# A change to a kernel

A Trainium2 kernel in raw Bass. Each change is traced through the code before it is run; then its result is given, and at the end why.

## The inputs

From the reference program:

~~~python
kernel_name = 'mk_vit_tower_cls_d2_tok_img768_r4_ea8677'
~~~

The reference program's inputs, by name, type and shape:

~~~text
x: float32 [32, 3, 96, 96]
cls_tok: float32 [1, 1, 192]
L0_tok_W: float32 [768, 192]
L0_tok_b: float32 [192]
L0_tok_positions: float32 [1, 192, 14, 14]
L0_tok_cls_embedding: float32 [1, 1, 192]
L0_attn_A_w1: float32 [192, 384]
L0_attn_A_b1: float32 [384]
L0_attn_A_w2: float32 [384, 16]
L0_attn_A_b2: float32 [16]
L0_attn_B_w1: float32 [192, 384]
L0_attn_B_b1: float32 [384]
L0_attn_B_w2: float32 [384, 16]
L0_attn_B_b2: float32 [16]
L0_attn_C_w1: float32 [192, 384]
L0_attn_C_b1: float32 [384]
L0_attn_C_w2: float32 [384, 16]
L0_attn_C_b2: float32 [16]
L0_attn_d_w1: float32 [192, 192]
L0_attn_d_b1: float32 [192]
L0_attn_d_w2: float32 [192, 192]
L0_attn_d_b2: float32 [192]
L0_attn_D_param: float32 [192]
L0_attn_log_dt: float32 [192]
L0_ffn_Wr: float32 [8, 192]
L0_ffn_Wi: float32 [8, 768, 192]
L0_ffn_bi: float32 [8, 768]
L0_ffn_Wo: float32 [8, 192, 768]
L0_ffn_bo: float32 [8, 192]
L1_attn_down_W: float32 [192, 96]
L1_attn_down_b: float32 [96]
L1_attn_up_W: float32 [96, 192]
L1_attn_up_b: float32 [192]
L1_attn_f_in_W: float32 [96, 384]
L1_attn_f_conv_w: float32 [192, 4]
L1_attn_f_conv_b: float32 [192]
L1_attn_f_xproj_W: float32 [192, 56]
L1_attn_f_dt_W: float32 [24, 192]
L1_attn_f_dt_b: float32 [192]
L1_attn_f_A_log: float32 [192, 16]
L1_attn_f_D: float32 [192]
L1_attn_f_out_W: float32 [192, 96]
L1_attn_f_ln_g: float32 [96]
L1_attn_f_ln_b: float32 [96]
L1_attn_b_in_W: float32 [96, 384]
L1_attn_b_conv_w: float32 [192, 4]
L1_attn_b_conv_b: float32 [192]
L1_attn_b_xproj_W: float32 [192, 56]
L1_attn_b_dt_W: float32 [24, 192]
L1_attn_b_dt_b: float32 [192]
L1_attn_b_A_log: float32 [192, 16]
L1_attn_b_D: float32 [192]
L1_attn_b_out_W: float32 [192, 96]
L1_attn_b_ln_g: float32 [96]
L1_attn_b_ln_b: float32 [96]
L1_ffn_router_w: float32 [8, 192]
L1_ffn_router_b: float32 [8]
L1_ffn_expert_w: float32 [8, 192, 192]
L1_ffn_expert_b: float32 [8, 192]
~~~

## The kernel

This version passes the check below. Parts that the changes do not touch are left out, as marked.

~~~python
import numpy as np
import concourse.bass as bass
from concourse import mybir
from contextlib import ExitStack
BATCH, SEQ, D = 32, 38, 192
GROUPS = 4
IMG = BATCH // GROUPS
T = IMG * SEQ
HALF = T // 2
GRID = 6
NP = GRID * GRID
KP, PDIM = 6, 128
DM, DR = 128, 64
PK = T + HALF
# ... lines 15 to 17 left out
QB = 2
MAIN_BLOCKS, FEAT_BLOCKS = DM // FB, D // FB
REST_BLOCKS = FEAT_BLOCKS - MAIN_BLOCKS
QSTEPS = FEAT_BLOCKS // QB
SLOTS, AHEAD, EXPS = 4, 2, 3
# ... lines 23 to 28 left out
STARTS = (0, 101, 202)
# ... lines 30 to 35 stand in the diff
assert BLOCKS % 3 == 0
SCATTERS = 16 * (2 * TILES + 1)
M_CHAIN = 17
NBLK = 128
# ... lines 40 to 71 left out
    def __init__(self, sem, per_group, start=0):
        self.sem, self.per_group, self.start = sem, per_group, start
    def after(self, g, k):
        return g * self.per_group + (self.start + k)
# ... lines 76 to 79 left out
def vit_tower(nc, x_p, c128a, c64a, c128, c64, ex_m, ex_r, ex_b, out_m, out_r):
    fp32, bf16, i32, u32 = mybir.dt.float32, mybir.dt.bfloat16, mybir.dt.int32, mybir.dt.uint32
    ALU, ACT, AX = mybir.AluOpType, mybir.ActivationFunctionType, mybir.AxisListType
    with ExitStack() as ctx:
        def sb(name, shape, dt=fp32):
            return ctx.enter_context(nc.sbuf_tensor(name, shape, dt))
        def sem(name):
            return ctx.enter_context(nc.semaphore(name))
        def sig(name, per_group):
            return Signal(sem(name), per_group)
# ... lines 90 to 93 left out
        eps_col = sb("eps_col", [128, 1])
# ... lines 95 to 105 left out
        def cm(name, a=0, b=None, p=128, p0=0):
            buf, (at, width) = (CMA, ATA[name]) if name in ATA else (CM, AT[name])
            return buf[p0:p, at + a:at + (width if b is None else b)]
        def cr(name, a=0, b=None):
            buf, (at, width) = (CRA, ATRA[name]) if name in ATRA else (CR, ATR[name])
            return buf[:, at + a:at + (width if b is None else b)]
        def halves(name, of=None):
            get = cm if of is None else of
            return (get(name, 0, 128), get(name, 192, 320), get(name, 128, 256))
        ones_tw = sb("ones_tw", [TW, TW])
        P, M, Q = Stage(), Stage(), Stage()
# ... lines 117 to 130 left out
        def gate_buffers(s, name):
            s.LWK = sb(name + "_LW", [128, T])
            s.LW = s.LWK[0:EXPERTS, :]
# ... lines 134 to 141 stand in the diff
            s.OM = sb(name + "_OM", [128, PK])
            s.WV = sb(name + "_WV", [128, PK])
            s.TM = sb(name + "_TM", [128, PK])
# ... lines 145 to 148 left out
        M.Cm, M.Cr, M.VE, M.RS, M.SQm, M.SQr, M.SQrK = Q.Cm, Q.Cr, Q.VE, Q.RS, Q.SQm, Q.SQr, Q.SQrK
        gate_buffers(M, "m")
        gate_buffers(Q, "q")
        M.ACCK = sb("m_ACC", [128, TILES * D + DR])
        M.ACC = M.ACCK[:, 0:TILES * D].rearrange("p (t n) -> p t n", t=TILES)
# ... lines 154 to 157 left out
        HID = sb("HID", [128, 10, T])
        HIDrK = sb("HIDr", [128, T])
# ... lines 160 to 179 left out
        XT = sb("XT", [128, 3, 2, 128])
# ... lines 181 to 190 stand in the diff
        GA = xp[0:TW, :, :].rearrange("p k t -> p (k t)")[:, 0:2 * TILES * D].rearrange("p (t k n) -> p t k n", k=2, n=D)
# ... lines 192 to 205 left out
        L.Cm, L.Cr, L.VE, L.RS, L.SQm, L.SQr, L.Xm, L.Xr = P.Cm, P.Cr, P.VE, P.RS, P.SQm, P.SQr, M.Xm, M.Xr
        L.Hm, L.Hr, L.HrK, L.XrK, L.SQrK = P.Hm, P.Hr, P.HrK, M.XrK, P.SQrK
        HBm, HBr = HID[:, 0, :], HID[0:DR, 1, :]
# ... lines 209 to 216 stand in the diff
        outs_d = nc.dram_tensor("outs_d", [BLOCKS * 128, D], fp32, kind="Internal").ap()
        gates_d = nc.dram_tensor("gates_d", [EXPERTS, T], fp32, kind="Internal").ap()
        rows_d = nc.dram_tensor("rows_d", [2, 2, D, T], fp32, kind="Internal").ap()
# ... lines 220 to 250 left out
        M.acc_started, M.back_T = sig("m_acc_started", 1), sig("m_back_T", 1)
        Q.gates_ready, Q.gates_T, Q.gates_T_ready = (sig("q_" + x, 1) for x in ("gates_ready", "gates_T", "gates_T_ready"))
        P.w_ready, Q.w_ready, base_ready = sig("p_w_ready", 1), sig("q_w_ready", 2), sig("base_ready", 1)
# ... lines 254 to 256 left out
        P.rows_written, rows_written = both_passes("rows_written", 96)
        P.landed, landed = zip(*(both_passes(f"landed{i}", 32 * QSTEPS // SLOTS) for i in range(SLOTS)))
        (P.b_times_w, b_times_w), (P.decay_ready, decay_ready) = (both_passes(x, QSTEPS) for x in ("b_times_w", "decay_ready"))
        P.scanned, q_scanned = both_passes("q_scanned", QSTEPS)
        P.product, q_product = both_passes("q_product", QSTEPS)
        P.summed, q_summed = both_passes("q_summed", QSTEPS)
        b_mm, c_mm, c_copied, y_taken = sig("b_mm", 2), sig("c_mm", 2), sig("c_copied", 2), sig("y_taken", 2)
        P.residual, M.residual, Q.residual = sig("p_residual", 1), sig("m_residual", 1), sig("q_residual", 1)
        P.chain, M.chain, Q.chain = sig("p_chain", 1), sig("m_chain", M_CHAIN), sig("q_chain", 19)
        PREP.chain, NORM.chain = sig("prep_chain", 10), sig("norm_chain", 2)
        P.work = P
        hb_copied = sig("hb_copied", 1)
        xtok_mm, xtok_copied = sig("xtok_mm", 2), sig("xtok_copied", 2)
# ... lines 270 to 277 left out
        hid_mm, hid_ready = sig("hid_mm", 11), sig("hid_ready", 11)
# ... lines 279 to 285 stand in the diff
        bott_mm, bott_ready = sig("bott_mm", 1), sig("bott_ready", 1)
# ... lines 287 to 309 left out
        def follows(p):
            return None if p is None or p + 1 == GROUPS else p + 1
# ... lines 312 to 345 left out
        def _(sp):
# ... lines 347 to 363 left out
            def fill_slot(k, c, slot, signal):
                for kind, ring in enumerate((dAq, BBq)):
                    rows, per, j = rows_d[k, kind, 0:DM, :], MAIN_BLOCKS, c * QB
                    if j >= MAIN_BLOCKS:
                        rows, per, j = rows_d[k, kind, DM:D, :], REST_BLOCKS, j - MAIN_BLOCKS
                    rows = rows.rearrange("(i j) t -> i j t", j=per)[:, j:j + QB, :].rearrange("i j t -> i (j t)")
# ... lines 370 to 375 left out
            def first(s, p, m):
                if s is not None:
                    sp.wait_ge(P.rows_written.sem, P.rows_written.after(s, 96))
                for c in range(QSTEPS):
                    if c == 5:
# ... lines 381 to 383 left out
                            sp.dma_start(h_rd[m], M.Hr[:, :]).then_inc(h_stored.sem, 16)
# ... lines 385 to 391 stand in the diff
                    if s == 0 and c >= SLOTS:
# ... lines 393 to 458 left out
            def read_rows(g, k, c):
                n, slot = k * QSTEPS + c, c % SLOTS
# ... lines 461 to 504 left out
        def _(pool):
# ... lines 506 to 511 left out
            nc.gpsimd.memset(eps_col[:, :], EPS).then_inc(prep_pool, 1)
            nc.gpsimd.memset(WXR[:, :, :], 0.0).then_inc(prep_pool, 1)
            def decay_step(s, c):
# ... lines 515 to 529 stand in the diff
                                            XTOK[0:TW, t, :], None).then_inc(scattered.sem, 16)
# ... lines 531 to 597 left out
                        gate_inputs(tail, n - MIX_FROM)
# ... lines 599 to 613 stand in the diff
                act.wait_ge(s.ln_centred.sem, s.ln_centred.after(g, 2 * li + 1))
                nc.scalar.activation(s.SQm, s.Cm[:, :], ACT.Square).then_inc(s.ln_squares.sem, 1)
# ... lines 616 to 633 stand in the diff
                        act.wait_ge(s.ln_var.sem, s.ln_var.after(g, 1))
                        log_of(s, 128, bank, s.ln_log)
# ... lines 636 to 638 left out
            def logits(s, g, bank, bias):
                act.wait_ge(s.logits_mm.sem, s.logits_mm.after(g, 1))
                kw = {} if bias is None else {"bias": bias}
# ... lines 642 to 663 stand in the diff
                nc.scalar.activation(DT24, PS[0:RANK, Z_BANK, 0:T], ACT.Copy).then_inc(dt24_ready.sem, 1)
            def raw_steps(g, k):
                d = "fb"[k]
                act.wait_ge(c_mm.sem, c_mm.after(g, k + 1))
                nc.scalar.activation(DIRS[k].Cw, PS[:, X_BANK, 0:T], ACT.Copy).then_inc(c_copied.sem, 1)
                act.wait_ge(dt_mm.sem, dt_mm.after(g, k + 1))
                for h, cols in enumerate(MAIN_REST):
                    nc.scalar.activation(DIRS[k].DL[:, cols], PS[:, Z_BANK, cols], ACT.Identity, bias=cm(d + "dtb", h, h + 1))
                    last = nc.scalar.activation(DIRS[k].TM[:, cols], PS[:, Z_BANK, cols], ACT.Abs, bias=cm(d + "dtb", h, h + 1))
                last.then_inc(dt_raw.sem, 1)
            def step_logs(g, k, out):
# ... lines 675 to 680 stand in the diff
                    log_of(Q, BN, AFTER_BANK[out[1] - 1], bn_log)
                if g is not None:
# ... lines 683 to 688 stand in the diff
            def q_decay(g, k, c):
                slot = c % SLOTS
# ... lines 691 to 696 stand in the diff
# ... lines 697 to 702 left out
            def p_decay(g, c):
# ... lines 704 to 713 stand in the diff
                act.wait_ge(out_mm.sem, out_mm.after(g, k + 1))
                nc.scalar.activation(DIRS[k].YT, PS[0:BN, AFTER_BANK[k], 0:T], ACT.Copy).then_inc(out_copied.sem, 1)
# ... lines 716 to 718 left out
            def delta(s, p):
# ... lines 720 to 726 stand in the diff
                    if s is not None and n + AHEAD < QSTEPS:
# ... lines 728 to 769 stand in the diff
                        nc.scalar.activation(XTOK[0:TW, 0:2, :], PS[0:TW, MEAN_BANK, 0:2 * D].rearrange("p (t n) -> p t n", n=D), ACT.Copy).then_inc(xtok_copied.sem, 1)
                        act.wait_ge(xtok_mm.sem, xtok_mm.after(m, 2))
                        nc.scalar.activation(XTOK[0:TW, 2, :], PS[0:TW, MEAN_BANK, 0:D], ACT.Copy).then_inc(xtok_copied.sem, 1)
            first_pass(act, first)
            def gelus(i, p):
# ... lines 775 to 777 left out
                for h in range(2):
# ... lines 779 to 784 stand in the diff
# ... lines 785 to 812 left out
            def part_b(g, tail, nxt):
                for n in range(QSTEPS):
# ... lines 815 to 837 left out
                    if tail is not None:
                        if n == 3:
                            logits(Q, tail, Q_BANK, cm("er_b", p=EXPERTS))
                            nc.scalar.activation(Q.XrK[DR:128, :], Q.Xr, ACT.Copy).then_inc(x_doubled.sem, 1)
# ... lines 842 to 847 stand in the diff
# ... lines 848 to 852 left out
        def _(dve):
# ... lines 854 to 864 left out
            links = {}
# ... lines 866 to 869 left out
            def centre(s, src, g, li, bank):
                dve.wait_ge(s.ln_mean.sem, s.ln_mean.after(g, li + 1))
                nc.vector.tensor_tensor(s.Cm[:, :], src.Hm[:, :], PS[:, bank, 0:T], ALU.subtract).then_inc(s.ln_centred.sem, 1)
                nc.vector.tensor_tensor(s.Cr[:, :], src.Hr[:, :], PS[0:DR, bank, 0:T], ALU.subtract).then_inc(s.ln_centred.sem, 1)
            def scale(s, g, li):
                dve.wait_ge(s.ln_rstd.sem, s.ln_rstd.after(g, li + 1))
                nc.vector.tensor_tensor(s.Xm[:, :], s.Cm[:, :], s.RS[:, :], ALU.mult)
                nc.vector.tensor_tensor(s.Xr[:, :], s.Cr[:, :], s.RS[0:DR, :], ALU.mult).then_inc(s.ln_x.sem, 1)
# ... lines 878 to 915 left out
            def route(g):
                (L, q, oh1, oh2, pos, pair), (m1, m2, gap, ratio, den, inv, w2, rk) = gate_views(M)
                kw1, kw2 = (KEEP[:, :, 2 * EXPERTS + j] for j in range(2))
                dve.wait_ge(M.ratio_ready.sem, M.ratio_ready.after(g, 1))
                link(M, g, nc.vector.tensor_scalar(den, ratio, 1.0, None, ALU.add))
                link(M, g, nc.vector.reciprocal(kw1, den))
                nc.vector.tensor_tensor(kw2, ratio, kw1, ALU.mult)
# ... lines 923 to 934 left out
            def gates_rows(s, g, bank):
                dve.wait_ge(s.gates_T.sem, s.gates_T.after(g, 1))
                nc.vector.tensor_copy(s.LW, PS[0:EXPERTS, bank, 0:T]).then_inc(s.gates_T_ready.sem, 1)
# ... lines 938 to 940 left out
            def first_b_product(g, c):
                slot = c % SLOTS
# ... lines 943 to 949 stand in the diff
                if c == 0:
# ... lines 951 to 960 stand in the diff
                nc.vector.tensor_tensor_scan(flat(STq[:, c % 2], False), flat(dAq[:, slot], False),
                                             flat(BBq[:, slot], False), 0.0, ALU.mult, ALU.add).then_inc(P.scanned.sem, 1)
            def b_product(g, k, c):
                slot = c % SLOTS
                if c == 0:
                    dve.wait_ge(b_mm.sem, b_mm.after(g, k + 1))
                dve.wait_ge(landed[slot].sem, landed[slot].after(g, 32 * landings(k, c)))
                nc.vector.tensor_tensor(BBq[:, slot], BBq[:, slot], PS[:, BW_BANK[k], 0:T].unsqueeze(1).broadcast_to([128, QB, T]),
                                        ALU.mult).then_inc(b_times_w.sem, 1)
            def direction_step(g, k, c):
                n, slot, back = k * QSTEPS + c, c % SLOTS, k == 1
# ... lines 972 to 975 left out
                dve.wait_ge(b_times_w.sem, b_times_w.after(g, n + 1))
                dve.wait_ge(decay_ready.sem, decay_ready.after(g, n + 1))
                if n >= 2 or not is_first(g):
                    dve.wait_ge(q_product.sem, q_product.after(g, n - 1))
# ... lines 980 to 985 stand in the diff
                    nc.vector.tensor_copy(hv[:, :, 0:2], cm(cls, p=rows).unsqueeze(1).broadcast_to([rows, IMG, 2]))
                    dve.wait_ge(tok_mm.sem, tok_mm.after(g, k + 1))
                    last = nc.vector.tensor_tensor(hv[:, :, 2:SEQ],
                                                   PS[0:rows, bank, 0:IMG * NP].rearrange("p (b t) -> p b t", t=NP),
                                                   pos[:, :].unsqueeze(1).broadcast_to([rows, IMG, NP]), ALU.add)
                last.then_inc(P.residual.sem, 1)
                dve.wait_ge(P.residual.sem, P.residual.after(g, 1))
            def first_scan_input(g):
                dve.wait_ge(delta_ready.sem, delta_ready.after(g, 1))
                dve.wait_ge(packed_x.sem, packed_x.after(g, 1))
                link(P, g, nc.vector.tensor_scalar(P.OM[:, :], P.DL[:, :], -1.0, 1.0, ALU.mult, ALU.add))
                for h, cols in enumerate(MAIN_REST):
                    nc.vector.scalar_tensor_tensor(P.WV[:, cols], P.OM[:, cols], dt0[:, h:h + 1], P.UP[:, cols], ALU.mult, ALU.mult)
                nc.vector.memset(seqs(P.DL[:, :])[:, :, 0:1], 0.0).then_inc(P.w_ready.sem, 1)
                for rows, cols, toks, feats in PARTS:
                    x, h, D0 = (P.Xm, P.Hm, cm("D0", 0, 1)) if feats.start == 0 else (P.Xr, P.Hr, cm("D0", 1, 2, p=DR))
                    last = nc.vector.scalar_tensor_tensor(BASE[g % 2][rows, cols], x[:, toks], D0, h[:, toks], ALU.mult, ALU.add)
                last.then_inc(base_ready.sem, 1)
# ... lines 1004 to 1042 left out
            def output_norm(g, k):
# ... lines 1044 to 1047 left out
                nc.vector.tensor_scalar(YS[:, k, :], Q.Cm[0:BN, :], cm(d + "lng", 0, 1, p=BN), cm(d + "lng", 1, 2, p=BN),
                                        ALU.mult, ALU.add).then_inc(bn_done.sem, 1)
            def first(s, p, m):
                links[M], links[P] = 0, 0
                for n in range(QSTEPS):
                    if s is not None:
                        first_step(s, n)
# ... lines 1055 to 1084 stand in the diff
            dve.wait_ge(table, 1)
# ... lines 1086 to 1091 left out
            used, blocks, start, delta, end, last_b = (counts[:, j, :] for j in range(6))
            which, expert, before, place, place2 = (block_f[:, j, :] for j in range(5))
# ... lines 1094 to 1246 left out
        def _(pe):
# ... lines 1248 to 1250 left out
            def mm(out, lhsT, rhs, first, last):
                return nc.tensor.matmul(out, lhsT, rhs, start=first, stop=last)
            def both(out, s, wm, wr):
                mm(out, wm, s.Xm[:, :], True, False)
                return mm(out, wr, s.XrK[:, :], False, True)
            def mean(s, src, g, li, bank):
                mm(PS[:, bank, 0:T], ones_d[:, :], src.Hm[:, :], True, False)
                mm(PS[:, bank, 0:T], ones_d[:, :], src.HrK[:, :], False, True).then_inc(s.ln_mean.sem, 1)
            def variance(s, g, li, bank):
                pe.wait_ge(s.ln_squares.sem, s.ln_squares.after(g, 2 * li + 2))
                mm(PS[:, bank, 0:T], ones_d[:, :], s.SQm, True, False)
                mm(PS[:, bank, 0:T], ones_d[:, :], s.SQrK[:, :], False, True).then_inc(s.ln_var.sem, 1)
# ... lines 1263 to 1271 stand in the diff
                    last = mm(PS[:, bank, 0:T], cm("m2_w", k * NBLK, (k + 1) * NBLK), HID[:, k, :], j == 0, j == 2)
                return last
            def logits(s, g, bank, wm, wr):
                pe.wait_ge(s.ln_x.sem, s.ln_x.after(g, s.ln_x.per_group))
                both(PS[:, bank, 0:T], s, wm, wr).then_inc(s.logits_mm.sem, 1)
# ... lines 1277 to 1341 left out
                mm(PS[0:BN, AFTER_BANK[k], 0:T], ones_bn[:, :], DIRS[k].YT, True, True).then_inc(bn_mean.sem, 1)
# ... lines 1343 to 1351 stand in the diff
                    else:
                        at = FEAT_BLOCKS - 1 - j
                        mm(PS[:, bank, T:PK], cm("gsumr", DR + at, DR + at + 128), x[:, 0:HALF], j == MAIN_BLOCKS, False)
                        last = mm(PS[:, bank, T:PK], cm("gsumr", at, at + 128), x[:, HALF:T], False, j == FEAT_BLOCKS - 1)
                return last
            def first_sum(g, c):
# ... lines 1358 to 1370 stand in the diff
                    mm(PS[0:TW, MEAN_BANK, col:col + DM], M.Xm[:, a:a + TW], cm("ident"), True, True)
                    last = mm(PS[0:TW, MEAN_BANK, col + DM:col + D], M.XrK[:, a:a + TW], cm("ident", 0, DR), True, True)
                last.then_inc(xtok_mm.sem, 1)
# ... lines 1374 to 1381 left out
            def patch_products(g, k):
                lo = (0, DM)[k]
# ... lines 1384 to 1460 stand in the diff
                pe.wait_ge(s_block[p], 16 * i + 16)
# ... lines 1462 to 1612 left out
    I = {k: np.asarray(v) for k, v in inp.items()}
# ... lines 1614 to 1707 left out
def kernel(**inputs):
# ... lines 1709 to 1713 left out
    out_m = nc.dram_tensor("out_m", (GROUPS, DM, T), mybir.dt.float32, kind="ExternalOutput").ap()
    out_r = nc.dram_tensor("out_r", (GROUPS, DR, T), mybir.dt.float32, kind="ExternalOutput").ap()
    vit_tower(nc, *args, out_m, out_r)
    got = run_bass_kernel_spmd(nc, [arrays], core_ids=[0]).results[0]
    both = np.concatenate([got["out_m"], got["out_r"]], axis=1).reshape(GROUPS, D, IMG, SEQ)
    return np.ascontiguousarray(both.transpose(0, 2, 3, 1).reshape(BATCH, SEQ, D))
~~~

## The check

Each version is built for the chip and then run in the instruction-level simulator with its race detector on. The run must end, and the outputs must be finite and agree with the reference within bounds. A version can fail by a data race, a semaphore race, a deadlock, NaN or inf, wrong values, a read of memory that it has not written, or a refusal by the build. The simulator fills memory that was never written with NaN and refuses most reads of bytes that still belong to an earlier tile.

## Change 1, to the kernel above

~~~diff
--- before.py
+++ after.py
@@ -30,6 +30,7 @@
 EPS = 1e-5
 A_MIN, A_MAX = 1e-13, 3e22
 RESTART = 1e16
+LN_AND_EXP = 6
 PAIRS = GROUPS * TILES * TW * 2
 CAP_BLOCKS = -(-GROUPS * TILES * TW // 128)
 BLOCKS = (PAIRS + EXPERTS * 127) // 128
@@ -134,8 +135,9 @@
             s.gateK = sb(name + "_gate", [128, 12 * TILES * EXPERTS])
             s.gate = s.gateK[:, 0:8 * TILES * EXPERTS].rearrange("p (j t e) -> p j t e", j=8, t=TILES)
             s.gs = sb(name + "_gs", [128, 8, TILES])
+        VK = sb("V", [NBLK, 2 * T])
+        P.V, Q.V = VK[:, 0:T], VK[:, T:2 * T]
         def scan_buffers(s, name):
-            s.V = sb(name + "_V", [NBLK, T])
             s.R = sb(name + "_R", [NBLK, T])
             s.DL = sb(name + "_DL", [128, PK])
             s.UP = sb(name + "_UP", [128, PK])
@@ -181,10 +183,11 @@
         dAq, BBq = (x[:, :].rearrange("p (a b t) -> p a b t", a=SLOTS, b=QB) for x in (dAK, BBK))
         EXq = aP[:, :, :, :].rearrange("p a n k -> p (a n k)")[:, 0:EXPS * QB * T].rearrange("p (a b t) -> p a b t", a=EXPS, b=QB)
         PRq = PRK[:, :].rearrange("p (a b t) -> p a b t", a=2, b=QB)
+        PR3 = (PRq[:, 0], PRq[:, 1], VK[:, :].rearrange("p (b t) -> p b t", b=QB))
         STq = STK[:, :].rearrange("p (a b t) -> p a b t", a=2, b=QB)
         passed = BBK[0:TW, 0:2 * BLOCKS * EXPERTS].rearrange("p (a b e) -> p a b e", a=2, e=EXPERTS)
         BASE = (Q.UP, Q.TM)
-        AS, CS = (P.R, Q.R), (P.V, Q.V)
+        AS = (P.R, Q.R)
         HX = HID[:, :, :].rearrange("p j t -> p (j t)")[:, 0:3 * FT * 128].rearrange("p (b f t) -> p b f t", f=FT, t=128)
         XB, YB = (xp[:, :, :].rearrange("p k t -> p (k t)")[:, j * 3 * D:(j + 1) * 3 * D].rearrange("p (b n) -> p b n", n=D)
                   for j in range(2))
@@ -209,8 +212,11 @@
         PS = ctx.enter_context(nc.psum_tensor("PS", [128, 8, 512], fp32))
         Y_BANK = (3, 0)
         MEAN_BANK, ROUTE_BANK = 4, 7
+        B1_BANK, C1_BANK = 1, 2
         HIDDEN_ORDER = (9, 10, 0, 1, 2, 3, 4, 5, 6, 7, 8)
         HIDDEN_BANKS = (5, 6)
+        def hidden_bank(g, i):
+            return (HIDDEN_BANKS + (Y_BANK[g % 2],))[i % 3]
         X_BANK, Z_BANK, L_BANK, Q_BANK, QR_BANK = 6, 5, 5, 7, 4
         AFTER_BANK, BW_BANK = Y_BANK, (1, 2)
         slots_d = nc.dram_tensor("slots_d", [EXPERTS * CAP_BLOCKS * 128, D], fp32, kind="Internal").ap()
@@ -279,7 +285,7 @@
         a_mm, b1_mm, c1_mm = sig("a_mm", 1), sig("b1_mm", 1), sig("c1_mm", 1)
         a_ready, b1_ready, c1_ready = sig("a_ready", 1), sig("b1_ready", 1), sig("c1_ready", 1)
         delta_mm, delta_ready, packed_x = sig("delta_mm", 1), sig("delta_ready", 1), sig("packed_x", 1)
-        ap_ready, b_times_a = sig("ap_ready", QSTEPS), sig("b_times_a", QSTEPS)
+        ap_ready, c_times_a = sig("ap_ready", QSTEPS), sig("c_times_a", QSTEPS)
         gates_out, gates_in = sig("gates_out", 16), sig("gates_in", 48)
         x_doubled, x_gated, mix_mm = sig("x_doubled", 1), sig("x_gated", MIX_PARTS), sig("mix_mm", 1)
         shift_ready, shift_exp = sig("shift_ready", 1), sig("shift_exp", 1)
@@ -385,7 +391,7 @@
                         if follows(p) is not None:
                             sp.wait_ge(tok_mm.sem, tok_mm.after(p, 2))
                             sp.dma_start(xp[:, :, :], x_p[p + 1]).then_inc(s_x, 16)
-                    if c == QSTEPS - 1 and p is not None:
+                    if c == 9 and p is not None:
                         write_first_rows(p)
                     if s is not None:
                         read_first_rows(s, c)
@@ -515,15 +521,12 @@
                 slot = c % SLOTS
                 pool.wait_ge(P.landed[slot].sem, P.landed[slot].after(s, 32 * landings(0, c)))
                 pool.wait_ge(P.decay_ready.sem, P.decay_ready.after(s, c + 1))
-                nc.gpsimd.tensor_tensor(dAq[:, slot], dAq[:, slot], EXq[:, c % EXPS], ALU.mult).then_inc(ap_ready.sem, 1)
+                now, before = dAq[:, slot].rearrange("p b t -> p (b t)"), EXq[:, c % EXPS].rearrange("p b t -> p (b t)")
+                nc.gpsimd.tensor_tensor(now[:, 1:], now[:, 1:], before[:, 0:QB * T - 1], ALU.mult).then_inc(ap_ready.sem, 1)
             def first_product(s, c):
-                if c == 0:
-                    pool.wait_ge(c1_ready.sem, c1_ready.after(s, 1))
+                pool.wait_ge(c_times_a.sem, c_times_a.after(s, c + 1))
                 pool.wait_ge(P.scanned.sem, P.scanned.after(s, c + 1))
-                if s or c >= 2:
-                    pool.wait_ge(P.summed.sem, P.summed.after(s, c - 1))
-                nc.gpsimd.tensor_tensor(PRq[:, c % 2], STq[:, c % 2], CS[s % 2][:, :].unsqueeze(1).broadcast_to([128, QB, T]),
-                                        ALU.mult).then_inc(P.product.sem, 1)
+                nc.gpsimd.tensor_tensor(PR3[c % 3], PR3[c % 3], STq[:, c % 2], ALU.mult).then_inc(P.product.sem, 1)
             def scatter(m, t):
                 for k in range(2):
                     pool.indirect_dma_start(slots_d[:, :], bass.IndirectOffsetOnAxis(slot_u[:, t, k:k + 1], 0),
@@ -599,15 +602,25 @@
             second_pass(pool, part_a, part_b)
         @block.scalar
         def _(act):
+            tables = [None]
+            def ln_and_exp():
+                if tables[0] != LN_AND_EXP:
+                    tables[0] = LN_AND_EXP
+                    act.add_instruction(mybir.InstLoadActFuncSet(name=nc.get_next_instruction_name(), engine=mybir.EngineType.Activation,
+                                                                 act_func_set_id=LN_AND_EXP))
+            ln_and_exp()
             act.wait_ge(s_const[0], 64)
             act.wait_ge(prep_pool, 1)
+            ln_and_exp()
             nc.scalar.activation(dt0[:, :], cm("log_dt"), ACT.Exp)
+            ln_and_exp()
             nc.scalar.activation(neg_dtq[:, :], cm("log_dtq"), ACT.Exp).then_inc(prep_act, 1)
             act.wait_ge(prep_act, 1)
             nc.scalar.mul(neg_dtq[:, :], neg_dtq[:, :], -1.0)
             nc.scalar.activation(posb_m[:, :], cm("posm"), ACT.Identity, bias=cm("tok_b", 0, 1))
             nc.scalar.activation(posb_r[:, :], cm("posr", p=DR), ACT.Identity, bias=cm("tok_b", 1, 2, p=DR)).then_inc(prep_act, 1)
             act.wait_ge(negA_bounded, 1)
+            ln_and_exp()
             nc.scalar.activation(negA[:, :], negA[:, :], ACT.Exp).then_inc(prep_act, 1)
             act.wait_ge(prep_act, 4)
             def squares(s, g, li):
@@ -616,18 +629,16 @@
                 act.wait_ge(s.ln_centred.sem, s.ln_centred.after(g, 2 * li + 2))
                 nc.scalar.activation(s.SQr, s.Cr[:, :], ACT.Square).then_inc(s.ln_squares.sem, 1)
             def log_of(s, rows, bank, log):
+                ln_and_exp()
                 nc.scalar.activation(s.VE[0:rows, :], PS[0:rows, bank, 0:T], ACT.Ln, bias=eps_col[0:rows, :]).then_inc(log.sem, 1)
             def power_of(s, rows, log, rstd, g, k):
                 act.wait_ge(log.sem, log.after(g, k))
+                ln_and_exp()
                 nc.scalar.activation(s.RS[0:rows, :], s.VE[0:rows, :], ACT.Exp, scale=-0.5).then_inc(rstd.sem, 1)
-            def both_rstd(p, m):
-                parts = [(s, g, bank) for s, g, bank in ((M, m, ROUTE_BANK), (P, p, MEAN_BANK)) if g is not None]
-                for s, g, bank in parts:
-                    act.wait_ge(s.ln_var.sem, s.ln_var.after(g, 1))
-                    nc.scalar.activation(s.VE[:, :], PS[:, bank, 0:T], ACT.Ln, bias=eps_col[:, :]).then_inc(s.ln_log.sem, 1)
-                for s, g, bank in parts:
-                    act.wait_ge(s.ln_log.sem, s.ln_log.after(g, 1))
-                    nc.scalar.activation(s.RS[:, :], s.VE[:, :], ACT.Exp, scale=-0.5).then_inc(s.ln_rstd.sem, 1)
+            def rstd(s, g, bank):
+                act.wait_ge(s.ln_var.sem, s.ln_var.after(g, 1))
+                log_of(s, 128, bank, s.ln_log)
+                power_of(s, 128, s.ln_log, s.ln_rstd, g, 1)
             def both_powers(t, x):
                 for s, g, bank in ((Q, t, Q_BANK), (L, x, L_BANK)):
                     if g is not None:
@@ -642,22 +653,28 @@
                 nc.scalar.activation(s.LW, PS[0:EXPERTS, bank, 0:T], ACT.Identity, **kw).then_inc(s.logits_ready.sem, 1)
             def ratio(s, g):
                 act.wait_ge(s.gap_ready.sem, s.gap_ready.after(g, 1))
+                ln_and_exp()
                 nc.scalar.activation(s.gs[0:TW, 3, :], s.gs[0:TW, 2, :], ACT.Exp).then_inc(s.ratio_ready.sem, 1)
             def hidden(g, first, last):
                 for i in range(first, last):
                     j = HIDDEN_ORDER[i]
                     act.wait_ge(hid_mm.sem, hid_mm.after(g, i + 1))
                     dst, rows = (HID[:, j, :], 128) if j < 10 else (HIDr, DR)
-                    nc.scalar.activation(dst, PS[0:rows, HIDDEN_BANKS[i % 2], 0:T], ACT.Silu,
+                    tables[0] = None
+                    nc.scalar.activation(dst, PS[0:rows, hidden_bank(g, i), 0:T], ACT.Silu,
                                          bias=cm("m1_b", j, j + 1, p=rows)).then_inc(hid_ready.sem, 1)
             def inputs(g, k):
                 d, s = "fb"[k], DIRS[k]
                 act.wait_ge(in_mm.sem, in_mm.after(g, 2 * k + 1))
+                tables[0] = None
                 nc.scalar.activation(s.ZS, PS[:, Z_BANK, 0:PK], ACT.Silu)
                 act.wait_ge(in_mm.sem, in_mm.after(g, 2 * k + 2))
                 for h, cols in enumerate(MAIN_REST):
+                    tables[0] = None
                     nc.scalar.activation(s.UP[:, cols], PS[:, X_BANK, cols], ACT.Silu, bias=cm(d + "cb", h, h + 1))
+                tables[0] = None
                 nc.scalar.activation(s.URr[:, 0:HALF], PS[0:DR, X_BANK, T:PK], ACT.Silu, bias=cm(d + "cb", 1, 2, p=DR))
+                tables[0] = None
                 nc.scalar.activation(s.URr[:, HALF:T], PS[DR:128, X_BANK, T:PK], ACT.Silu, bias=cm(d + "cb", 1, 2, p0=DR)).then_inc(u_ready.sem, 1)
             def projected(g, k):
                 act.wait_ge(dt24_mm.sem, dt24_mm.after(g, k + 1))
@@ -675,6 +692,7 @@
                 if g is not None:
                     s = DIRS[k]
                     act.wait_ge(dt_raw.sem, dt_raw.after(g, k + 1))
+                    ln_and_exp()
                     nc.scalar.activation(s.OM[:, :], s.TM[:, :], ACT.Exp, scale=-1.0).then_inc(exp_dt.sem, 1)
                 if out is not None:
                     act.wait_ge(bn_var.sem, bn_var.after(*out))
@@ -683,6 +701,7 @@
                     act.wait_ge(exp_dt.sem, exp_dt.after(g, k + 1))
                     if k or not is_first(g):
                         act.wait_ge(Q.w_ready.sem, Q.w_ready.after(g, k))
+                    ln_and_exp()
                     nc.scalar.activation(LZ, s.OM[:, :], ACT.Ln, bias=1.0).then_inc(log_dt_ready.sem, 1)
                 if out is not None:
                     power_of(Q, BN, bn_log, bn_rstd, *out)
@@ -691,6 +710,7 @@
                 act.wait_ge(landed[slot].sem, landed[slot].after(g, 32 * landings(k, c)))
                 for i in range(QB):
                     j = k * FEAT_BLOCKS + c * QB + i
+                    ln_and_exp()
                     last = nc.scalar.activation(dAq[:, slot, i, :], dAq[:, slot, i, :], ACT.Exp, scale=negA[:, j:j + 1])
                 last.then_inc(decay_ready.sem, 1)
             def decay_ahead(g, k, c):
@@ -704,10 +724,11 @@
                 if c == 0:
                     act.wait_ge(a_ready.sem, a_ready.after(g, 1))
                 if g or c >= EXPS:
-                    act.wait_ge(b_times_a.sem, b_times_a.after(g, c - EXPS + 1))
+                    act.wait_ge(c_times_a.sem, c_times_a.after(g, c - EXPS + 1))
                     act.wait_ge(ap_ready.sem, ap_ready.after(g, c - EXPS + 1))
                 for i in range(QB):
                     j = c * QB + i
+                    ln_and_exp()
                     last = nc.scalar.activation(EXq[:, c % EXPS, i, :], AS[g % 2][:, :], ACT.Exp, scale=neg_dtq[:, j:j + 1])
                 last.then_inc(P.decay_ready.sem, 1)
             def output(g, k):
@@ -720,7 +741,9 @@
                 act.wait_ge(delta_mm.sem, delta_mm.after(p, 1))
                 if s is not None:
                     act.wait_ge(P.rows_written.sem, P.rows_written.after(s, 96))
+                tables[0] = None
                 nc.scalar.activation(P.DL[:, 0:T], PS[:, MEAN_BANK, 0:T], ACT.Sigmoid, bias=cm("d_b2", 0, 1))
+                tables[0] = None
                 nc.scalar.activation(P.DL[:, T:PK], PS[:, MEAN_BANK, T:PK], ACT.Sigmoid, bias=cm("d_b2", 1, 2)).then_inc(delta_ready.sem, 1)
             def first(s, p, m):
                 for n in range(QSTEPS):
@@ -728,42 +751,44 @@
                         p_decay(s, n + AHEAD)
                     elif p is not None and n + AHEAD >= QSTEPS:
                         p_decay(p, n + AHEAD - QSTEPS)
-                    if n == 2:
-                        if p is not None:
+                    if p is not None:
+                        if n == 0:
                             squares(P, p, 0)
-                        if m is not None:
+                        if n == 1:
+                            rstd(P, p, MEAN_BANK)
+                        if n == 2:
+                            hidden(p, 0, 3)
+                        if n == (3 if s is None else 4):
+                            act.wait_ge(P.ln_x.sem, P.ln_x.after(p, 1))
+                            if s is not None:
+                                act.wait_ge(P.w_ready.sem, P.w_ready.after(s, 1))
+                            nc.scalar.activation(P.UP[:, 0:T], P.Xm[:, :], ACT.Copy)
+                            nc.scalar.activation(P.UP[0:DR, T:PK], P.Xr[:, 0:HALF], ACT.Copy)
+                            nc.scalar.activation(P.UP[DR:128, T:PK], P.Xr[:, HALF:T], ACT.Copy).then_inc(packed_x.sem, 1)
+                            delta(s, p)
+                        if n == 3:
+                            hidden(p, 3, 6)
+                        if n == 4:
+                            hidden(p, 6, 9)
+                        if n == 5:
+                            hidden(p, 9, 11)
+                        if n == 6:
+                            act.wait_ge(a_mm.sem, a_mm.after(p, 1))
+                            nc.scalar.activation(AS[p % 2][:, :], PS[:, Y_BANK[p % 2], 0:T], ACT.Abs, bias=cm("m2_b", 0, 1)).then_inc(a_ready.sem, 1)
+                    if m is not None:
+                        if n == 2:
                             squares(M, m, 0)
-                    if n == 3:
-                        both_rstd(p, m)
-                    if n == 4:
-                        if m is not None:
+                        if n == 3:
+                            rstd(M, m, ROUTE_BANK)
+                        if n == 4:
                             logits(M, m, ROUTE_BANK, None)
-                        if p is not None:
-                            hidden(p, 0, 4)
-                    if n == 5 and p is not None:
-                        act.wait_ge(P.ln_x.sem, P.ln_x.after(p, 1))
-                        if s is not None:
-                            act.wait_ge(P.w_ready.sem, P.w_ready.after(s, 1))
-                        nc.scalar.activation(P.UP[:, 0:T], P.Xm[:, :], ACT.Copy)
-                        nc.scalar.activation(P.UP[0:DR, T:PK], P.Xr[:, 0:HALF], ACT.Copy)
-                        nc.scalar.activation(P.UP[DR:128, T:PK], P.Xr[:, HALF:T], ACT.Copy).then_inc(packed_x.sem, 1)
-                        if s is None:
-                            delta(s, p)
-                        hidden(p, 4, 8)
-                    if n == 6 and p is not None:
-                        hidden(p, 8, 11)
-                        if s is not None:
-                            delta(s, p)
-                    if n == 7:
-                        if m is not None:
+                        if n == 7:
                             ratio(M, m)
-                        if p is not None:
-                            act.wait_ge(a_mm.sem, a_mm.after(p, 1))
-                            nc.scalar.activation(AS[p % 2][:, :], PS[:, HIDDEN_BANKS[1], 0:T], ACT.Abs, bias=cm("m2_b", 0, 1)).then_inc(a_ready.sem, 1)
-                            act.wait_ge(b1_mm.sem, b1_mm.after(p, 1))
-                            nc.scalar.activation(PS[:, BW_BANK[p % 2], 0:T], PS[:, BW_BANK[p % 2], 0:T], ACT.Identity, bias=cm("m2_b", 1, 2)).then_inc(b1_ready.sem, 1)
-                            act.wait_ge(c1_mm.sem, c1_mm.after(p, 1))
-                            nc.scalar.activation(CS[p % 2][:, :], PS[:, HIDDEN_BANKS[0], 0:T], ACT.Identity, bias=cm("m2_b", 2, 3)).then_inc(c1_ready.sem, 1)
+                    if n == 11 and p is not None:
+                        act.wait_ge(b1_mm.sem, b1_mm.after(p, 1))
+                        nc.scalar.activation(PS[:, B1_BANK, 0:T], PS[:, B1_BANK, 0:T], ACT.Identity, bias=cm("m2_b", 1, 2)).then_inc(b1_ready.sem, 1)
+                        act.wait_ge(c1_mm.sem, c1_mm.after(p, 1))
+                        nc.scalar.activation(PS[:, C1_BANK, 0:T], PS[:, C1_BANK, 0:T], ACT.Identity, bias=cm("m2_b", 2, 3)).then_inc(c1_ready.sem, 1)
                     if n == 8 and m is not None:
                         act.wait_ge(xtok_mm.sem, xtok_mm.after(m, 1))
                         act.wait_ge(scatter_free.sem, scatter_free.after(m, 1))
@@ -779,6 +804,7 @@
                     act.wait_ge(wide_mm.sem, wide_mm.after(b, h + 1))
                     for j in range(HALF_FT):
                         f = h * HALF_FT + j
+                        tables[0] = None
                         last = nc.scalar.activation(HX[:, p, f, :], PS[:, WIDE_BANK + 2 * p + h, j * 128:(j + 1) * 128], ACT.Gelu,
                                                     bias=WX[:, p, FFN + f:FFN + f + 1])
                     last.then_inc(gelu_ready.sem, 1)
@@ -842,6 +868,7 @@
                         if n == 5:
                             ratio(Q, tail)
                             act.wait_ge(shift_ready.sem, shift_ready.after(tail, 1))
+                            ln_and_exp()
                             nc.scalar.activation(Q.gate[0:TW, 7], Q.gate[0:TW, 6], ACT.Exp).then_inc(shift_exp.sem, 1)
                     if n == 6:
                         if nxt is not None:
@@ -943,7 +970,7 @@
                 if c == 0:
                     dve.wait_ge(b1_ready.sem, b1_ready.after(g, 1))
                 dve.wait_ge(P.landed[slot].sem, P.landed[slot].after(g, 32 * landings(0, c)))
-                nc.vector.tensor_tensor(BBq[:, slot], BBq[:, slot], PS[:, BW_BANK[g % 2], 0:T].unsqueeze(1).broadcast_to([128, QB, T]),
+                nc.vector.tensor_tensor(BBq[:, slot], BBq[:, slot], PS[:, B1_BANK, 0:T].unsqueeze(1).broadcast_to([128, QB, T]),
                                         ALU.mult).then_inc(P.b_times_w.sem, 1)
             def first_step(g, c):
                 slot = c % SLOTS
@@ -951,10 +978,14 @@
                     first_b_product(g, 0)
                 if c + 1 < QSTEPS:
                     first_b_product(g, c + 1)
+                if c == 0:
+                    dve.wait_ge(c1_ready.sem, c1_ready.after(g, 1))
+                dve.wait_ge(P.decay_ready.sem, P.decay_ready.after(g, c + 1))
+                if g or c >= 3:
+                    dve.wait_ge(P.summed.sem, P.summed.after(g, c - 2))
+                nc.vector.tensor_tensor(PR3[c % 3], EXq[:, c % EXPS], PS[:, C1_BANK, 0:T].unsqueeze(1).broadcast_to([128, QB, T]),
+                                        ALU.mult).then_inc(c_times_a.sem, 1)
                 dve.wait_ge(P.b_times_w.sem, P.b_times_w.after(g, c + 1))
-                dve.wait_ge(P.decay_ready.sem, P.decay_ready.after(g, c + 1))
-                nc.vector.tensor_tensor(BBq[:, slot], BBq[:, slot], EXq[:, c % EXPS], ALU.mult).then_inc(b_times_a.sem, 1)
-                dve.wait_ge(b_times_a.sem, b_times_a.after(g, c + 1))
                 dve.wait_ge(ap_ready.sem, ap_ready.after(g, c + 1))
                 if g or c >= 2:
                     dve.wait_ge(P.product.sem, P.product.after(g, c - 1))
@@ -980,6 +1011,8 @@
                 nc.vector.tensor_tensor_scan(flat(STq[:, c % 2], back), flat(dAq[:, slot], back),
                                              flat(BBq[:, slot], back), 0.0, ALU.mult, ALU.add).then_inc(q_scanned.sem, 1)
             def tokens(g):
+                if g:
+                    dve.wait_ge(base_ready.sem, base_ready.after(g - 1, 1))
                 for k in range(2):
                     Hs, rows, pos, cls, bank = ((P.Hm, 128, posb_m, "cls_m", HIDDEN_BANKS[0]), (P.Hr, DR, posb_r, "cls_r", HIDDEN_BANKS[1]))[k]
                     hv = seqs(Hs[:, :])
@@ -1055,30 +1088,33 @@
                     if n == 0:
                         if m is not None:
                             first_scan_output(m, m - 1)
-                        if p is not None:
+                        if s is None and p is not None:
                             tokens(p)
+                            centre(P, P, p, 0, MEAN_BANK)
                     if n == 1:
-                        if p is not None:
-                            centre(P, P, p, 0, MEAN_BANK)
-                        if m is not None:
-                            centre(M, M, m, 0, ROUTE_BANK)
-                    if n == 3:
                         if p is not None:
                             scale(P, p, 0)
                         if m is not None:
-                            scale(M, m, 0)
+                            centre(M, M, m, 0, ROUTE_BANK)
+                    if n == 3 and m is not None:
+                        scale(M, m, 0)
+                    if n == 5 and p is not None:
+                        first_scan_input(p)
+                        assert links[P] == P.chain.per_group, links[P]
                     if n == 6 and m is not None:
                         dve.wait_ge(scatter_free.sem, scatter_free.after(m, 1))
                         gates_top(M, m, ROUTE_BANK)
-                    if n == 7:
-                        if p is not None:
-                            first_scan_input(p)
-                            assert links[P] == P.chain.per_group, links[P]
-                        if m is not None:
-                            route(m)
+                    if n == 7 and m is not None:
+                        route(m)
                     if n == 8 and m is not None:
                         give_slots(m)
                         assert links[M] == M.chain.per_group, ("M", links[M])
+                    if follows(p) is not None:
+                        if n == 10:
+                            links[P] = 0
+                            tokens(p + 1)
+                        if n == 11:
+                            centre(P, P, p + 1, 0, MEAN_BANK)
             dve.wait_ge(prep_act, 3)
             dve.wait_ge(s_const[1], 32)
             nc.vector.tensor_copy(run[:, :], cm("eoff", p=TW)).then_inc(table, 1)
@@ -1263,9 +1299,9 @@
             def hidden(g, first, last):
                 for i in range(first, last):
                     a = HIDDEN_ORDER[i] * 128
-                    if i >= 2:
-                        pe.wait_ge(hid_ready.sem, hid_ready.after(g, i - 1))
-                    both(PS[:, HIDDEN_BANKS[i % 2], 0:T], P, cm("m1_w", a, a + 128), cr("m1_w", a, a + 128)).then_inc(hid_mm.sem, 1)
+                    if i >= 3:
+                        pe.wait_ge(hid_ready.sem, hid_ready.after(g, i - 2))
+                    both(PS[:, hidden_bank(g, i), 0:T], P, cm("m1_w", a, a + 128), cr("m1_w", a, a + 128)).then_inc(hid_mm.sem, 1)
             def states(g, which, bank):
                 for j in range(3):
                     k = 3 * which + j
@@ -1343,9 +1379,9 @@
             def direction_var(g, k):
                 pe.wait_ge(bn_squares.sem, bn_squares.after(g, k + 1))
                 mm(PS[0:BN, AFTER_BANK[k], 0:T], ones_bn[:, :], Q.SQm[0:BN, :], True, True).then_inc(bn_var.sem, 1)
-            def add_states(bank, c):
+            def add_states(bank, c, products):
                 for i in range(QB):
-                    j, x = c * QB + i, PRq[:, c % 2, i, :]
+                    j, x = c * QB + i, products[:, i, :]
                     if j < MAIN_BLOCKS:
                         at = MAIN_BLOCKS - 1 - j
                         last = mm(PS[:, bank, 0:T], cm("gsum", at, at + 128), x, j == 0, j == MAIN_BLOCKS - 1)
@@ -1358,13 +1394,13 @@
                 pe.wait_ge(P.product.sem, P.product.after(g, c + 1))
                 if c == 0 and g >= 2:
                     pe.wait_ge(scan_out.sem, scan_out.after(g - 2, 1))
-                add_states(Y_BANK[g % 2], c).then_inc(P.summed.sem, 1)
+                add_states(Y_BANK[g % 2], c, PR3[c % 3]).then_inc(P.summed.sem, 1)
             def sum_step(g, k, c):
                 n = k * QSTEPS + c
                 pe.wait_ge(q_product.sem, q_product.after(g, n + 1))
                 if c == 0 and not is_first(g):
                     pe.wait_ge(bn_log.sem, bn_log.after(g - 1, k + 1))
-                add_states(Y_BANK[k], c).then_inc(q_summed.sem, 1)
+                add_states(Y_BANK[k], c, PRq[:, c % 2]).then_inc(q_summed.sem, 1)
             def token_rows(g, tiles):
                 for t in tiles:
                     a, col = STARTS[t], t % 2 * D
@@ -1384,77 +1420,86 @@
                 for j in range(KP):
                     last = mm(PS[:, HIDDEN_BANKS[k], 0:IMG * NP], cm("tok_W", j * D + lo, j * D + lo + 128), xp[:, j, :], j == 0, j == KP - 1)
                 last.then_inc(tok_mm.sem, 1)
-            def patches(p):
+            def patches(p, k):
                 pe.wait_ge(s_tok, 16)
                 pe.wait_ge(s_x, 16 * p + 16)
                 if p:
-                    pe.wait_ge(c1_ready.sem, c1_ready.after(p - 1, 1))
-                patch_products(p, 0)
-                patch_products(p, 1)
+                    pe.wait_ge(hid_ready.sem, hid_ready.after(p - 1, 11))
+                patch_products(p, k)
+            def token_mean(p):
+                pe.wait_ge(P.residual.sem, P.residual.after(p, 1))
+                mean(P, P, p, 0, MEAN_BANK)
+            def to_delta(p):
+                pe.wait_ge(hid_ready.sem, hid_ready.after(p, 2))
+                (mw, ml, mu), (rw, rl, ru) = halves("d_w2"), halves("d_w2", cr)
+                out = PS[:, MEAN_BANK, :]
+                mm(out[:, 0:T], mw, HID[:, 9, :], True, False)
+                mm(out[:, 0:T], rw, HIDrK[:, :], False, True)
+                mm(out[:, T:PK], ml, HID[:, 9, 0:HALF], True, False)
+                mm(out[:, T:PK], rl, HIDrK[:, 0:HALF], False, False)
+                mm(out[:, T:PK], mu, HID[:, 9, HALF:T], False, False)
+                mm(out[:, T:PK], ru, HIDrK[:, HALF:T], False, True).then_inc(delta_mm.sem, 1)
             def first(s, p, m):
                 if p == 0:
-                    patches(0)
+                    patches(0, 0)
+                    patches(0, 1)
                     pe.wait_ge(blank, BLANKS)
                     pe.wait_ge(s_const[0], 64)
+                    token_mean(0)
                 for n in range(QSTEPS):
                     if n == 0 and m is not None:
                         first_sum(m, QSTEPS - 1)
                     if n == 1:
                         if p is not None:
-                            pe.wait_ge(P.residual.sem, P.residual.after(p, 1))
-                            mean(P, P, p, 0, MEAN_BANK)
+                            variance(P, p, 0, MEAN_BANK)
                         if m is not None:
                             pe.wait_ge(scan_out.sem, scan_out.after(m, 1))
                             mean(M, M, m, 0, ROUTE_BANK)
-                    if n == 4:
-                        if m is not None:
+                    if p is not None:
+                        if n == 2:
+                            pe.wait_ge(P.ln_x.sem, P.ln_x.after(p, 1))
+                            hidden(p, 0, 3)
+                        if n == (3 if s is None else 4):
+                            to_delta(p)
+                        if n == 3:
+                            hidden(p, 3, 6)
+                        if n == 4:
+                            hidden(p, 6, 9)
+                        if n == 5:
+                            hidden(p, 9, 11)
+                        if n == 6:
+                            pe.wait_ge(hid_ready.sem, hid_ready.after(p, 11))
+                            states(p, 0, Y_BANK[p % 2]).then_inc(a_mm.sem, 1)
+                    if m is not None:
+                        if n == 4:
                             pe.wait_ge(s_const[1], 32)
                             pe.wait_ge(s_const[2], 32)
                             logits(M, m, ROUTE_BANK, cm("r_w", 0, 128), cr("r_w", 0, 128))
-                        if p is not None:
-                            pe.wait_ge(P.ln_x.sem, P.ln_x.after(p, 1))
-                            hidden(p, 0, 4)
-                    if n == 5:
-                        if p is not None:
-                            pe.wait_ge(hid_ready.sem, hid_ready.after(p, 2))
-                            (mw, ml, mu), (rw, rl, ru) = halves("d_w2"), halves("d_w2", cr)
-                            out = PS[:, MEAN_BANK, :]
-                            mm(out[:, 0:T], mw, HID[:, 9, :], True, False)
-                            mm(out[:, 0:T], rw, HIDrK[:, :], False, True)
-                            mm(out[:, T:PK], ml, HID[:, 9, 0:HALF], True, False)
-                            mm(out[:, T:PK], rl, HIDrK[:, 0:HALF], False, False)
-                            mm(out[:, T:PK], mu, HID[:, 9, HALF:T], False, False)
-                            mm(out[:, T:PK], ru, HIDrK[:, HALF:T], False, True).then_inc(delta_mm.sem, 1)
-                            hidden(p, 4, 8)
-                        if m is not None:
+                        if n == 5:
                             logits_T(M, m, ROUTE_BANK)
-                    if n == 6 and p is not None:
-                        hidden(p, 8, 11)
-                    if n == 7:
-                        if p is not None:
-                            pe.wait_ge(hid_ready.sem, hid_ready.after(p, 11))
-                            states(p, 0, HIDDEN_BANKS[1]).then_inc(a_mm.sem, 1)
-                            if p >= 2:
-                                pe.wait_ge(P.b_times_w.sem, P.b_times_w.after(p - 2, QSTEPS))
-                            states(p, 1, BW_BANK[p % 2]).then_inc(b1_mm.sem, 1)
-                            states(p, 2, HIDDEN_BANKS[0]).then_inc(c1_mm.sem, 1)
-                        if m is not None:
+                        if n == 7:
                             ranks(m)
                             if p is not None:
                                 pe.wait_ge(delta_ready.sem, delta_ready.after(p, 1))
                             token_rows(m, (0, 1))
-                    if n == 8 and m is not None:
-                        pe.wait_ge(xtok_copied.sem, xtok_copied.after(m, 1))
-                        token_rows(m, (2,))
-                    if n == 10 and follows(p) is not None:
-                        patches(p + 1)
+                        if n == 8:
+                            pe.wait_ge(xtok_copied.sem, xtok_copied.after(m, 1))
+                            token_rows(m, (2,))
+                    if n in (8, 9) and follows(p) is not None:
+                        patches(p + 1, n - 8)
+                    if n == 11 and p is not None:
+                        if s is not None:
+                            pe.wait_ge(P.b_times_w.sem, P.b_times_w.after(s, QSTEPS))
+                        states(p, 1, B1_BANK).then_inc(b1_mm.sem, 1)
+                        if follows(p) is not None:
+                            token_mean(p + 1)
+                        if s is not None:
+                            pe.wait_ge(c_times_a.sem, c_times_a.after(s, QSTEPS))
+                        states(p, 2, C1_BANK).then_inc(c1_mm.sem, 1)
                     if s is not None and n:
                         first_sum(s, n - 1)
-                    if n == 2:
-                        if p is not None:
-                            variance(P, p, 0, MEAN_BANK)
-                        if m is not None:
-                            variance(M, m, 0, ROUTE_BANK)
+                    if n == 2 and m is not None:
+                        variance(M, m, 0, ROUTE_BANK)
             first_pass(pe, first)
             def turn(i, p):
                 b = 3 * i + p
~~~

### Trace

1. Hunks in order.
- A constant `LN_AND_EXP = 6`.
- `VK [NBLK, 2*T]` replaces two `V` buffers; `P.V`, `Q.V` are its halves.
- `PR3` is three product buffers, the third being `VK`; `CS` goes.
- `B1_BANK, C1_BANK = 1, 2`; `hidden_bank` adds `Y_BANK[g % 2]` as third hidden bank.
- `b_times_a` becomes `c_times_a`.
- SP writes rows at `c == 9`.
- Pool multiplies `dAq` by a shifted `EXq`; the product is in place in `PR3`.
- ACT gets explicit table loads, `rstd`, and an earlier schedule.
- DVE: `first_step` forms C times EX; `tokens(p + 1)` and `centre` move to steps 10 and 11, `first_scan_input` to 5.
- PE: three hidden banks, `add_states` takes products, `states` 1 and 2 move to step 11, `token_mean(p + 1)` to step 11.

2. Sizes. T = 8*38 = 304, HALF = 152, PK = 456. The value of `FB` is left out; the steps up to `n == 11` fit QSTEPS = 12, which is taken here. Then 12 divides by EXPS = 3, SLOTS = 4 and the three products, so ring indices stay aligned from group to group. `VK` takes the same 2*304 columns as the two old buffers, so space does not grow.

3. Is the new recurrence the same function? Old: h_t = dA_t E_t h_{t-1} + B_t E_t, output C h. With g = h/E: g_t = dA_t E_{t-1} g_{t-1} + B_t, output C E g. The Pool line multiplies `now[:, 1:]` by `before[:, 0:QB * T - 1]`, which is that shift. Column 0 keeps its value against scan initial 0.0. Column T takes E from the other block, but the decay there is 0: `memset(seqs(P.DL[:, :])[:, :, 0:1], 0.0)`. The algebra holds.

4. Ring `PR3`. DVE writes `PR3[c % 3]` after `P.summed.after(g, c - 2)`: at c = 3 that is value 1, so product 0 has been summed. At g = 1, c = 0 it is 10, covering product 9 of group 0, the last user of buffer 0; at c = 2 it is 12. Pool waits `c_times_a(c + 1)` and `scanned(c + 1)`; PE waits `product`. `STq` reuse is held by the kept wait `P.product.after(g, c - 1)`.

5. Ring `EXq`. Its readers are now DVE (`c_times_a`) and Pool (`ap_ready`). `p_decay` waits both at `c - EXPS + 1`. DVE reads after `P.decay_ready(c + 1)`. The scan still waits `b_times_w` for `BBq` and `ap_ready` for `dAq`; the removed wait belonged to a removed write.

6. Operand rules. C times EX has one PSUM input on DVE; the Pool operands are all SBUF. The ACT in-place writes into banks 1 and 2 are fp32.

7. Banks 1 and 2. PE waits `P.b_times_w.after(s, QSTEPS)` before writing bank 1 and `c_times_a.after(s, QSTEPS)` before bank 2. ACT adds the bias after `b1_mm` and `c1_mm`; DVE reads after `b1_ready` and `c1_ready`. No overlap remains in either bank.

8. Hidden bank `Y_BANK[p % 2]`. Group m = p - 2 used it. PE waits `scan_out.after(m, 1)` at n = 1, before hidden unit 2 at n = 2. Group s uses the other Y bank. Unit i waits `hid_ready(i - 2)`, so unit i - 3 of the same bank was read. `states(p, 0)` waits for all 11. First sums for p follow `a_ready` through `decay_ready` and `product`.

9. Can step 11 deadlock? PE: `b_times_w(s, 12)` comes from DVE `first_step(10)`. `token_mean(p + 1)` needs DVE `tokens` at n = 10, which need `tok_mm` from PE at n = 8 and 9. `c_times_a(s, 12)` needs `decay_ready(s, 12)`, from ACT at n = 9, and `summed(s, 9)`, from PE at n = 9. ACT at n = 11 needs `c_times_a(s, 11)`, then `b1_mm` and `c1_mm`. DVE `centre` at 11 needs the mean that PE issues before its wait on `c_times_a`. No cycle. At round 0, PE issues `token_mean(0)` before the loop and DVE does `tokens(0)` at n = 0.

10. The earlier middle part. ACT n = 0 squares, PE n = 1 variance, ACT n = 1 `rstd`, DVE n = 1 `scale`, PE n = 2 hidden. `to_delta` at 3 or 4 writes bank 4 after `ln_x`, so the variance was read. `delta` still waits `rows_written(s)`, whose writes are now issued at c = 9, after `w_ready` of DVE step 5. `write_first_rows` already stood ahead of the last read of s, so the earlier place adds no new overlap provided that the two `rows_d` copies alternate; the choosing line is left out.

11. `tokens(p + 1)` overwrites `P.Hm`, `P.Hr` at n = 10. Their last reader is the BASE product on DVE at n = 5, closed by the new `dve.wait_ge(base_ready.sem, base_ready.after(g - 1, 1))`. The `centre` at n = 11 overwrites `P.Cm` after DVE's own `scale`, itself after the squares through `ln_rstd`.

12. Bank 4 and `token_mean(p + 1)` at n = 11. Delta's read is closed: `first_scan_input` waits `delta_ready`, then DVE issues the residual. But ACT copies XTOK tile 2 out of bank 4 at n = 8, in the one round with m = 0 and p = 2. What orders that before PE's mean? The direct wait `xtok_copied.after(m, 1)` covers only tiles 0 and 1. DVE's residual follows `decay_ready(s, 11)`, which ACT issues at the start of n = 8, before the copy; `decay_ready(s, 12)` comes after it, but is waited for at DVE's step 11. The remaining path is Pool: scatters need XTOK, and Pool's `ap_ready` or `product(s, 10)` reach PE before n = 11. Pool's loop, its scatter waits and its look-ahead are left out, so neither a race nor its absence is shown.

13. Table loads. `tables[0]` is set to None before each Silu, Sigmoid and Gelu, so the next Exp or Ln reloads. The Trainium skill, on activation tables, names a set holding both exp and ln and says cheap functions are in every set; it does not give id 6. Loads for the other functions are left to the builder, as before. Nothing printed refuses the instruction.

14. Weighing. The data rings, banks 1, 2 and Y, and the waits at step 11 all close. The riskiest new access is the mean of group 3 into bank 4 at n = 11 against the tile 2 copy; `pe.wait_ge(P.residual.sem, P.residual.after(p, 1))` closes it only with an order through Pool that is not printed. A data race there ranks first among the ways to fail, with the table load second. The forecast is a pass with moderate confidence.

Verdict before the run: it passes the check (chance of passing: 66 in 100).

### Result

The version failed with a data race.

~~~text
PsumBankConflict: PSUM bank conflict (core 0): PE WRITE(PS) and the earlier Activation READ(PS) both use PSUM bank 4, partitions 0-31, and nothing orders them: the earlier instruction is Activation instruction #127 and engine PE is only synchronized with Activation instructions through #126.
Prior Instruction I-2309 : ACT Activation wait:S[xtok_mm]>=2 out=[dt.float32@m_ACC_set+384:[[640, 102], [1, 192]]] in=[dt.float32@PS_set+2048:[[4096, 102], [1, 192]], 0, 1, 0] func=ActivationFunctionType.Copy  update:S[xtok_copied]++1
Current Instruction I-5769 :  PE Matmult wait:S[p_residual]>=4 out=[dt.float32@PS_set+2048:[[4096, 128], [1, 304]]] in=[dt.float32@p_Hm_set:[[304, 128], [1, 304]], dt.float32@ones_d_set:[[128, 128], [1, 128]]] start_tensor_calc=True stop_tensor_calc=False tile_size=(128, 128) tile_position=(0, 0) 
~~~

## Trying a fix

Step 12 found this. Activation #127, the tile 2 copy waiting `xtok_mm` for 2, reads bank 4; PE's `token_mean(3)`, waiting `p_residual` for 4, is synchronized only through #126. PE needs `xtok_copied.after(m, 2)` directly before that mean, where no other matmul is delayed.

~~~diff
--- before.py
+++ after.py
@@ -1493,4 +1493,6 @@
                         states(p, 1, B1_BANK).then_inc(b1_mm.sem, 1)
                         if follows(p) is not None:
+                            if m is not None:
+                                pe.wait_ge(xtok_copied.sem, xtok_copied.after(m, 2))
                             token_mean(p + 1)
                         if s is not None:
~~~

The second `xtok_copied` increment belongs to the tile 2 copy, so the mean now starts after that read. The copy stands at ACT step 8 and needs only PE's step 8 matmuls and earlier work, so the wait at PE step 11 should close no cycle. No count or space changes. A fault hidden behind this one, in the new table load or the second pass's use of `VK`, remains the main risk. Chance of passing: 82 in 100.

The patched version passed the check.

The run confirms that this wait removes the reported conflict and that step 11 does not deadlock; the patched version was not run on a chip. It cures the fault. PE's later `states(p, 2, C1_BANK)` and first sums queue behind the wait, but `states(p, 2, C1_BANK)` already waits for `c_times_a(s, 12)`, which needs `decay_ready(s, 12)`, and ACT gives that at step 9, after the copy. DVE's `tokens(p + 1)` could carry the wait instead.

## Why change 1 failed

By the Trainium skill on PSUM, two engines must not touch one bank and quadrant at once. Before the change, the mean's residual followed the next round's `first_step(s, 0)`, whose `decay_ready` ACT gives at step 10, after the step 8 copy. A chip has the same missing order: overlap would raise `PSUM_COLLISION`, and an earlier write would put means into token rows. How often timing permits that was not run.

The trace in hindsight. Step 12 found the place and worked out correctly that the direct wait covers only tiles 0 and 1, and that `decay_ready(s, 11)` precedes the copy. The error is the weighing in step 14. It says that the `P.residual` wait closes the access "only with an order through Pool that is not printed", yet forecasts a pass. An order that no printed line supplies was credited, and the run's message shows that no path, through Pool or otherwise, supplied it.

The removed lines showed what was lost. The mean stood at step 1 of the next round, with `tokens(p)` at DVE's step 0. The look-ahead `p_decay(p, n + AHEAD - QSTEPS)` gave the first decay of the new s after the copy. Moving `tokens` to step 10 of the earlier round drops that link, and step 12 did not compare the two schedules.

The table load of step 13 stands in the patched version too and did not fail there. The recounted ring values in step 4 and the step 11 waits in step 9 hold.

To carry over. When a PSUM write is moved earlier in a software pipeline, find which wait ordered it after each other engine's last access, read or write, to the same bank and quadrants, and check at the new place what that wait, or another, still covers. If a bank is copied out in parts, a write by another engine that is meant to come after all the copies must be ordered after the completion of every part that reads the quadrants it writes, not only of the first.
